# A change to a kernel

A Trainium2 kernel in raw Bass. Each change is traced through the code before it is run; then its result is given, and at the end why.

## The inputs

From the reference program:

~~~python
kernel_name = 'mk_vit_tower_d1_tok_img768_r4_1faef9'
~~~

The reference program's inputs, by name, type and shape:

~~~text
x: float32 [64, 12, 224, 224]
L0_tok_channel_weights: float32 [12, 192]
L0_attn_Wq: float32 [192, 192]
L0_attn_bq: float32 [192]
L0_attn_Wk: float32 [192, 192]
L0_attn_bk: float32 [192]
L0_attn_Wv: float32 [192, 192]
L0_attn_bv: float32 [192]
L0_ffn_w_router: float32 [4, 192]
L0_ffn_gamma1: float32 [192]
L0_ffn_beta1: float32 [192]
L0_ffn_w1: float32 [1344, 192]
L0_ffn_b1: float32 [1344]
L0_ffn_w2: float32 [384, 960]
L0_ffn_b2: float32 [384]
~~~

## The kernel

This version passes the check below. Parts that the changes do not touch are left out, as marked.

~~~python
from contextlib import ExitStack
import numpy as np
import concourse.bass as bass
from concourse import mybir
ALU = mybir.AluOpType
ACT = mybir.ActivationFunctionType
AX = mybir.AxisListType
F32 = mybir.dt.float32
F16 = mybir.dt.float16
C, SIDE, PATCH = 12, 224, 16
GRID = SIDE // PATCH
T = GRID * GRID
HT = T // 2
D = 192
DC = D // 2
E = 4
CAP = T // 2
H, DH = 12, 16
HID = 4 * D
F1 = HID + 3 * D
NF = HID // 128
Z = 2 * C + 1
ZS = Z + 1
U = E * ZS
GRP = 8
QUAD = 4
PAIR = 2
TILES = 3
PLANES = PAIR * C // TILES
PP = PLANES * GRID
XROW = PATCH * SIDE
NX = 3
NSTACK = 3
KS = 96
MISC = 4
ONE = 1
# ... lines 37 to 45 stand in the diff
for _name, _w in (("ident", 128), ("plane", TILES * PAIR * C), ("mask8", 128), ("one13", 128),
                  ("mask4", 4 * 32 + 4 * 5), ("col8", GRP), ("col4", QUAD), ("rep25", 128), ("rep13", 128),
                  ("rep12", 24), ("mask2", 24), ("emask", 2 * E), ("last", U), ("rowsel", GRID), ("half", 16)):
    CONST[_name] = (_at, _w)
    _at += _w
NCONST = _at
def constants():
    c = np.zeros((128, NCONST), np.float32)
    def put(name, a):
        a = np.asarray(a, np.float32)
        at, w = CONST[name]
        c[: a.shape[0], at:at + w] = a.reshape(a.shape[0], w)
    p, q = np.arange(128)[:, None], np.arange(128)[None, :]
    put("ident", p == q)
    plane = np.zeros((PP, TILES, PAIR * C))
    for t in range(TILES):
        for r in range(PP):
            plane[r, t, t * PLANES + r // GRID] = 1
    put("plane", plane)
    put("mask8", p // 16 == q // 16)
    put("one13", (p == q) & (p % 16 == 13))
    j = np.arange(148)[None, :]
    put("mask4", np.where(j < 128, p // 32 == j // 32, p // 32 == (j - 128) // 5))
    put("col8", p // 16 == np.arange(GRP)[None, :])
    put("col4", p // 32 == np.arange(QUAD)[None, :])
    put("rep25", (q % 32 == p)[:Z])
    put("rep13", (q % 16 == p)[:13])
    k = np.arange(24)
    put("rep12", (k[None, :] % 12 == np.arange(12)[:, None]))
    put("mask2", k[None, :] // 12 == k[:, None] // 12)
    d = np.arange(DC)[:, None, None] + DC * np.arange(2)[None, :, None]
    put("emask", d < (D >> (E - 1 - np.arange(E)))[None, None, :])
    put("last", (np.arange(U) % ZS == Z)[None, :])
    put("rowsel", p[:PP] % GRID == np.arange(GRID)[None, :])
    put("half", np.full((128, 16), -0.5))
    return c
PIECES = GRID // 2
ROUNDS = -(-CAP // 8)
AHEAD = 3
SETUP_TILES = 3
FC2 = 6
MIX_LAG = 5
def pooling(dg, m, at, more=True, turn=1.2, behind=3.5):
    ops = []
    for t in range(TILES):
        for p in range(PIECES):
            slot = at[PIECES * t + p]
            ops.append((slot, ("pool", dg, m, t, p)))
        ops.append((slot + 1, ("own_row", dg, m, t)))
        if more or TILES * m + t + NX < TILES * GRP // PAIR:
            ops.append((slot + 2, ("fetch", dg, m, t)))
    ops += [(slot + behind, ("planes", dg, m)), (slot + behind + turn, ("tok", dg, m))]
    return ops
def steadily(start, pace):
    return [start + pace * k for k in range(TILES * PIECES)]
def cost(table, ops):
    return sum(table.get(op[0], 0) for op in ops if op[0] != "fc2" or table is TENSOR or op[3] == FC2 - 1)
def evenly(plan, count, first, end, quiet=(0, 0)):
    room = [0 if quiet[0] <= k < quiet[1] else max(cost(TENSOR, plan[k]) - cost(VECTOR, plan[k]), 0.05)
            for k in range(first, end)]
    upto = np.concatenate([[0], np.cumsum(room)])
    want = (np.arange(count) + 0.5) / count * upto[-1]
    where = np.searchsorted(upto, want, side="right") - 1
    return [first + int(k) for k in where]
def rounds(plan, dg, at):
    credit, r = 0, 0
    while r < ROUNDS:
        credit = min(credit + cost(TENSOR, plan[at]) - cost(VECTOR, plan[at]), 2)
        if credit > 0:
            plan[at].append(("choose", dg, r))
            credit -= VECTOR["choose"]
            r += 1
        at += 1
    return at
def routing(dg, at):
    ops = [(at, ("take", dg)), (at + 1, ("norm1_scale", dg)), (at + 3.5, ("norm1", dg)),
           (at + 4.5, ("norm1_turn", dg)), (at + 5.5, ("norm1_key", dg)), (at + 6.5, ("own_image", dg, 0, 0))]
    at += 7.5
    for i in range(GRP):
        if i + 1 < GRP:
            ops.append((at + 1.2 * i, ("own_image", dg, i + 1, 0)))
        ops.append((at + 1.2 * i, ("first_max", dg, i)))
    at += 1.2 * GRP
    ops += [(at, ("shift1", dg)), (at + 1, ("shift1_turn", dg)), (at + 2, ("shift1_key", dg)),
            (at + 3, ("own_image", dg, 0, 1))]
    at += 4
    for i in range(GRP):
        slot = at + i + i // QUAD
        if i + 1 < GRP:
            ops.append((slot, ("own_image", dg, i + 1, 1)))
        ops.append((slot, ("first_exp", dg, i)))
    for q in range(GRP // QUAD):
        for k, name in enumerate(("first_mix", "stream", "stream_turn", "stream_norm")):
            ops.append((at + (QUAD + 1) * (q + 1) - 0.5 + (k + 0.3 if k else 0), (name, dg, q)))
    at += 14
    ops += [(at, ("gate_scale", dg)), (at + 2, ("gate_logits", dg)), (at + 5, ("gates", dg)),
            (at + 7, ("gate_rows", dg)), (at + 7.5, ("weigh", dg))]
    at += 8
    return ops, at
def choosing(dg, at):
    return [(at, ("chosen", dg)), (at + 0.5, ("spread", dg))]
def turning(dg, at):
    ops = [(at, ("turn_u", dg, 0)), (at + 0.5, ("turn_u", dg, 1)), (at + 1, ("project", dg, 0)), (at + 1.7, ("stack", dg, 0))]
    return ops + [(at + 1 + 0.5 * i, ("turn_u", dg, i)) for i in range(2, GRP)]
def in_slots(ops):
    return [(int(np.floor(slot)), op) for slot, op in sorted(ops, key=lambda o: o[0])]
def in_order(ops):
    return [op for _, op in sorted(ops, key=lambda o: o[0])]
def prologue():
    front = []
    pieces = TILES * PIECES
    for m in range(GRP // PAIR):
        for slot, op in pooling(0, m, steadily(pieces * m, 1), True, 1.2 if m == GRP // PAIR - 1 else 7, 2.2):
            if op[0] not in ("pool", "fetch") or (op[0] == "pool" and TILES * m + op[3] >= SETUP_TILES) \
                    or (op[0] == "fetch" and TILES * m + op[3] >= SETUP_TILES):
                front.append((slot, op))
    end = pieces * GRP // PAIR + 3
    first, at = routing(0, end)
    front += first + [(at + 0.5 * r, ("choose", 0, r)) for r in range(ROUNDS)]
    front += [(end + 34.5, ("fuse", 0, 0)), (at - 4.5, ("fuse", 0, 1)), (at + 0.2, ("fuse", 0, 2))]
    front += choosing(0, at + 0.5 * ROUNDS + 1)
    front += pooling(1, 0, steadily(end + 9, 0.95))
# ... lines 168 to 173 stand in the diff
    return sum(plan, [])
def opening(dg, tail):
    plan = []
    last = GRP - 1
    for i in range(GRP):
        ops = []
        plan.append(ops)
        if i == 5:
            ops.append(("gate8", dg))
        if i == 0:
            ops += [("project", dg, 1), ("stack", dg, 1)]
        if i == 3:
            ops.append(("project", dg, 2))
        ops.append(("hidden", dg, i))
        if tail:
            if i == 0:
                ops.append(("mix", dg - 1, last, H // QUAD - 1))
            if i == 1:
                ops += [("norm_turn", dg - 1, last, half) for half in range(2)]
            if i == 2:
                ops.append(("norm_back", dg - 1, last))
            if 2 <= i < 2 + FC2 // 2:
                ops += [("fc2", dg - 1, last, k) for k in range(2 * (i - 2), 2 * (i - 2) + 2)]
        if i == 1:
            ops.append(("values", dg, 0))
        if 1 <= i < 7:
            ops += [("peak", dg, 0, h) for h in range(2 * (i - 1), 2 * (i - 1) + 2)]
        if i == 5:
            ops.append(("shift", dg, 0, 0))
    ops.append(("shift", dg, 0, 1))
    return plan
RESIDUAL = {(0, 5): 0, (0, 8): 1, (1, 5): 2, (1, 8): 3, (2, 5): 4, (2, 8): 5, (3, 11): 6, (4, 2): 7}
TAKE = 25
VECTOR = {"peak": 0.52, "choose": 1.05, "first_max": 0.52, "take": 0.9, "norm1_scale": 0.9, "norm1": 0.8, "shift1": 1,
          "stream": 0.9, "stream_norm": 1.2, "gate_scale": 0.2, "gate_logits": 1.8, "gates": 2, "gate_rows": 0.4,
          "weigh": 0.6, "chosen": 0.3, "spread": 2.2, "project": 1.3, "norm_turn": 0.65, "fc2": 0.75, "gate8": 1.2, "tok": 0.25}
TENSOR = {"peak": 0.35, "score": 0.35, "mix": 0.65, "fc2": 0.89, "hidden": 2, "project": 1.33, "values": 0.66,
          "residual": 0.66, "norm_turn": 0.4, "norm_back": 0.34, "shift": 0.2, "turn_u": 0.18, "planes": 1, "tok": 0.15,
          "first_max": 0.66, "first_exp": 0.66, "first_mix": 0.7, "stream": 0.25, "stream_turn": 0.2,
          "stream_norm": 0.5, "norm1_turn": 0.2, "norm1_key": 0.35, "shift1_turn": 0.2, "shift1_key": 0.35}
def body(pool_next, with_next):
    plan = []
    for i in range(GRP):
        fill = [[] for h in range(H)]
        if i:
            fill[2] = [("shift", 0, i, 1)] + fill[2]
            for half in range(2):
                fill[2 + half] = [("norm_turn", 0, i - 1, half)] + fill[2 + half]
            fill[5] = [("norm_back", 0, i - 1)] + fill[5]
            for k in range(FC2):
                fill[4 + k] = [("fc2", 0, i - 1, k)] + fill[4 + k]
        for h in range(H):
            if (i, h) in RESIDUAL:
                fill[h] = fill[h] + [("residual", 0, RESIDUAL[i, h])]
        if i + 1 < GRP:
            fill[8] = [("shift", 0, i + 1, 0)] + fill[8]
            fill[11] = [("values", 0, i + 1)] + fill[11]
        if i + 2 < GRP:
            fill[3 if i else 0].append(("stack", 0, i + 2))
        if i + 3 < GRP:
            fill[10] = [("project", 0, i + 3)] + fill[10]
        for h in range(H):
            ops = []
            plan.append(ops)
            if i + 1 < GRP:
                ops.append(("peak", 0, i + 1, h))
            ops.append(("score", 0, i, h))
            ops += fill[h]
            if h in (MIX_LAG, QUAD + MIX_LAG):
                ops.append(("mix", 0, i, h // QUAD - 1))
            if i and h == MIX_LAG - 4:
                ops.append(("mix", 0, i - 1, H // QUAD - 1))
    if not with_next:
        plan.append([("mix", 0, GRP - 1, H // QUAD - 1)])
        plan.append([("norm_turn", 0, GRP - 1, half) for half in range(2)])
        plan.append([("norm_back", 0, GRP - 1)])
        plan.append([("fc2", 0, GRP - 1, k) for k in range(FC2)])
        return sum(plan, [])
    plan += opening(1, True)
    front, at = routing(1, TAKE)
    for slot, op in in_slots(front):
        plan[slot].append(op)
    quiet = (int(at), H * GRP)
    at = rounds(plan, 1, int(at))
    for slot, op in in_slots(choosing(1, at + 1) + turning(1, at + 4)):
        plan[slot].append(op)
    pieces = TILES * PIECES
    at = evenly(plan, pieces * (GRP // PAIR - AHEAD), 0, TAKE - 4)
    front = []
    for m in range(AHEAD, GRP // PAIR):
        front += pooling(1, m, at[pieces * (m - AHEAD):], pool_next)
    if pool_next:
        at = evenly(plan, pieces * AHEAD, TAKE + 1, len(plan) - 3, quiet)
        for m in range(AHEAD):
            front += pooling(2, m, at[pieces * m:])
    for slot, op in in_slots(front):
# ... lines 270 to 289 left out
ONE_BANK = {"planes", "tok", "norm1_turn", "norm1_key", "first_max", "shift1_turn", "shift1_key", "first_exp",
            "first_mix", "stream", "stream_turn", "stream_norm", "gate_rows", "chosen", "turn_u", "residual", "values",
            "shift", "norm_turn", "norm_back"}
def plan_ring(ops):
    place, count, closed_at, open_ = {}, [0] * MISC, [-MISC + s for s in range(MISC)], set()
    for n, op in enumerate(ops):
        opens, closes = ring_of(op)
        for key in opens:
            free = [s for s in range(MISC) if s not in open_]
# ... lines 299 to 312 left out
def link_count(op):
    if op[0] == "choose" and op[2] == ROUNDS - 1:
        return 4
    return LINKS.get(op[0], 0)
def bass_vit_tower(nc, x, cw, Wq, bq, Wk, bk, Wv, bv, w_router, gamma, beta, w1, b1, w2, b2, consts, out):
# ... lines 318 to 324 left out
    with ctx:
        def sb(name, shape, dt=F32):
            return ctx.enter_context(nc.sbuf_tensor(name, shape, dt))
        def sem(name):
            return ctx.enter_context(nc.semaphore(name))
# ... lines 330 to 333 left out
        ident = const("ident")
# ... lines 335 to 373 left out
        both = sb("both", [HT, NRES * 2 * D + 2 * GRP * U])
# ... lines 375 to 385 left out
        M = sb("M", [U, F1])
        w2T = sb("w2T", [128, NF + 2, D])
        banks = [ctx.enter_context(nc.psum_tensor(f"bank{b}", [128, 512], F32)) for b in range(8)]
        score_ps = banks[0:2]
        peak_ps = banks[2:4]
        misc_ps = banks[4:8]
# ... lines 392 to 431 left out
        late_full, late_free = sem("late_full"), sem("late_free")
# ... lines 433 to 437 left out
        su_dve, su_pe, su_act, g_zero = sem("su_dve"), sem("su_pe"), sem("su_act"), sem("g_zero")
        bias_in = sem("bias_in")
        misc_full = [sem(f"misc_full{s}") for s in range(MISC)]
        misc_free = [sem(f"misc_free{s}") for s in range(MISC)]
# ... lines 442 to 478 left out
        class At:
            def __init__(self, section, g):
# ... lines 481 to 484 left out
                self.base = [sum(rings[s][1][k] for s in before) for k in range(MISC)]
# ... lines 486 to 493 left out
        def run(eng, steps):
            def walk(section, g):
                at = At(section, g)
                for op in sections[section]:
                    if op[0] in steps:
                        steps[op[0]](at, g + op[1], *op[1:])
                    at.links += link_count(op)
            walk("pro", 0)
            for g in range(NG - 2):
                walk("loop", g)
            walk("pen", NG - 2)
            walk("last", NG - 1)
# ... lines 506 to 522 left out
        for c in range(2):
            for f0 in range(0, 11, 4):
                fs = range(f0, min(f0 + 4, 11))
                end = min(128 * (fs[-1] + 1), F1)
                late_turns.append(([(w1_in[0:min(128, F1 - 128 * f), f, DC * c:DC * c + DC], 128 * (f - f0),
                                min(128, F1 - 128 * f), DC) for f in fs], w1T[:, c, 128 * f0:end]))
# ... lines 529 to 536 left out
        def _(sp):
# ... lines 538 to 540 left out
            for m, w in enumerate((Wq, Wk, Wv)):
                sp.dma_start(wa_in[:, m, :, :], w.rearrange("(o p) d -> p o d", p=DC)).then_inc(w_in, 16)
            sp.dma_start(cw_in[:, :], cw).then_inc(w_in, 16)
            for m, b in enumerate((bq, bk)):
# ... lines 545 to 551 left out
            for m, b in enumerate((gamma, beta)):
# ... lines 553 to 564 left out
            sp.wait_ge(late_free, len(late_turns))
# ... lines 566 to 573 left out
            def stack(at, G_, dg, i):
# ... lines 575 to 577 left out
                if i >= NSTACK:
                    for half in range(2):
                        sp.wait_ge(score_full[half], 6 * (n_ - NSTACK) + 6)
                for blk, (qp, kp) in enumerate(((0, 0), (0, 1), (1, 0))):
                    for m, st, part in ((0, qs, qp), (1, ks, kp)):
                        sp.dma_start(st[DH * blk:DH * blk + DH, s, :, :].rearrange("d (c h) t -> d c (h t)", c=2),
                                     qk_dram[i % 2, m, part].rearrange("c d w -> d c w")) \
                            .then_inc(stack_in[s], 16)
            def shift(at, G_, dg, i, part):
                n_ = G_ * GRP + i
                sp.wait_ge(shift_ready, 2 * n_ + part + 1)
                sp.dma_start(qs[KS:KS + 1, i % NSTACK, 6 * part:6 * part + 6, :],
                             shiftT[:, part, :]).then_inc(shift_in[part], 16)
            def fc2(at, G_, dg, i, k):
                if k == FC2 - 1:
                    n_ = G_ * GRP + i
                    sp.wait_ge(fin_ready, n_ + 1 + ONE)
                    sp.dma_start(out[bass.ds(n_, 1)].rearrange("a (h p) d -> p (a h) d", p=HT),
                                 fin[:, i % 2, :, :]).then_inc(out_done[i % 2], 16)
            run(sp, {"project": project, "stack": stack, "shift": shift, "fc2": fc2})
            for s in range(2):
                sp.wait_ge(out_done[s], 16 * B // 2 + ONE)
        @block.tensor
        def _(pe):
            pe.wait_ge(cst_in, 16)
            pe.wait_ge(w_in, 16 * W_LOADS)
            for n_, (parts, dst) in enumerate(turns):
                if n_ == 4:
                    pe.wait_ge(su_dve, 1)
                if n_ == NT - 1:
                    pe.wait_ge(turn_free, 5)
                    for m in range(2):
                        for c in range(2):
                            for d in range(2):
                                mm = pe.matmul(banks[0][0:DC, 12 * (2 * m + c):12 * (2 * m + c) + 12],
                                               wa_T[:, m, d, DC * c:DC * c + DC], cwcT[:, d, C:2 * C],
                                               start=(d == 0), stop=(d == 1))
                    mm.then_inc(su_pe, 1)
                    for d in range(2):
                        mm = pe.matmul(banks[1][0:Z, 0:D], cwcT[:, d, :], wa_T[:, 2, d, :],
                                       start=(d == 0), stop=(d == 1))
                    mm.then_inc(su_pe, 1)
                    pe.wait_ge(su_dve, 3)
                if n_ >= MISC:
                    pe.wait_ge(turn_free, n_ - MISC + 1)
                for src, at_, r, w in parts:
                    mm = pe.transpose(misc_ps[n_ % MISC][0:w, at_:at_ + r], src, ident[0:r, 0:r])
                mm.then_inc(turn_full, 1)
            pe.wait_ge(turn_free, NT)
            pe.wait_ge(su_act, 1)
            for c in range(2):
                mm = pe.matmul(banks[2][0:13, 0:13], QKp[:, 0, c, :], QKp[:, 1, c, :],
                               start=(c == 0), stop=(c == 1))
            mm.then_inc(su_pe, 1)
            for c in range(2):
                mm = pe.matmul(banks[3][0:Z, 0:Z], GcT[:, c, :], GcT[:, c, :], start=(c == 0), stop=(c == 1))
            mm.then_inc(su_pe, 1)
            for c in range(2):
                mm = pe.matmul(banks[0][0:Z, 64:64 + E], GcT[:, c, :], RT[:, c, :],
                               start=(c == 0), stop=(c == 1))
            mm.then_inc(su_pe, 1)
            pe.wait_ge(su_dve, 4)
            pe.matmul(banks[1][:, 0:128], const("rep13", 13), A_rep[:, :, :].rearrange("p a b -> p (a b)"),
                      start=True, stop=True).then_inc(su_pe, 1)
            pe.matmul(banks[2][:, 128:276], const("rep25", Z), S_rep[:, :], start=True, stop=True) \
                .then_inc(su_pe, 1)
            pe.matmul(banks[3][:, 128:128 + D], const("rep25", Z), Gc, start=True, stop=True) \
                .then_inc(su_pe, 1)
            pe.matmul(banks[0][0:24, 128:152], const("rep12", C), S12[:, :], start=True, stop=True) \
                .then_inc(su_pe, 1)
            pe.wait_ge(su_dve, 6)
            pe.wait_ge(zeroed, 1)
            def ring(at, *key):
                slot, k = at.uses(key)
                pe.wait_ge(misc_free[slot], k)
                return misc_ps[slot], misc_full[slot]
            def fuse(at, G_, dg, part):
                if part < 2:
                    if part == 0:
                        pe.wait_ge(w12_in, 16 * W12_LOADS)
# ... lines 658 to 667 stand in the diff
                for n4, (f, end) in enumerate(M_PARTS):
                    o = banks[n4][0:U, 0:end - f]
                    for c in range(2):
                        pe.matmul(o, L[:, c, :, :].rearrange("p e z -> p (e z)"), w1T[:, c, f:end],
# ... lines 672 to 677 stand in the diff
                for t in range(TILES):
                    mm = pe.matmul(ps[0:PAIR * C, 0:T],
                                   const("plane", PP)[:, PAIR * C * t:PAIR * C * t + PAIR * C],
                                   spread_p[:, t, :, :].rearrange("p a b -> p (a b)"),
                                   start=(t == 0), stop=(t == TILES - 1))
                mm.then_inc(full, 1)
            def tok(at, G_, dg, m):
                ps, full = ring(at, "tok", (dg, m))
                pe.wait_ge(planes_out, 4 * G_ + m + 1)
                for h in range(2):
                    mm = pe.matmul(ps[0:HT, 48 * h:48 * h + 48], planesT[:, HT * h:HT * h + HT], WI[:, :],
                                   start=True, stop=True)
                mm.then_inc(full, 1)
            def turn_x(at, key, ready, n_):
                ps, full = ring(at, *key)
                pe.wait_ge(ready, n_)
                for h in range(2):
                    mm = pe.transpose(ps[:, HT * h:HT * h + HT], x_tok[:, h, :, :], ident[0:HT, 0:HT])
                mm.then_inc(full, 1)
            def norm1_turn(at, G_, dg):
                turn_x(at, ("norm1_turn", (dg,)), a_ready, G_ + 1)
            def norm1_key(at, G_, dg):
                ps, full = ring(at, "norm1_key", (dg,))
                pe.wait_ge(aT_ready, 2 * G_ + 1)
                pe.matmul(ps[:, 0:T], Abd[:, 0, :], aT[:, :], start=True, stop=True).then_inc(full, 1)
            def first_max(at, G_, dg, i):
                ps, full = ring(at, "first_max", (dg, i))
                pe.wait_ge(tm_ready, 2 * GRP * G_ + i + 1)
                for h in range(2):
                    mm = pe.matmul(ps[0:HT, T * h:T * h + T], tm[:, i % 2, HT * h:HT * h + HT], aT[:, :],
                                   start=True, stop=True)
                mm.then_inc(full, 1)
            def shift1_turn(at, G_, dg):
                turn_x(at, ("shift1_turn", (dg,)), x_ready, G_ + 1)
            def shift1_key(at, G_, dg):
                ps, full = ring(at, "shift1_key", (dg,))
                pe.wait_ge(aT_ready, 2 * G_ + 2)
                pe.matmul(ps[:, 0:T], Abd[:, 1, :], xT[:, :], start=True, stop=True).then_inc(full, 1)
            def first_exp(at, G_, dg, i):
                ps, full = ring(at, "first_exp", (dg, i))
                pe.wait_ge(tm_ready, 2 * GRP * G_ + GRP + i + 1)
                for h in range(2):
                    mm = pe.matmul(ps[0:HT, T * h:T * h + T], aT[:, HT * h:HT * h + HT], tm[:, i % 2, :],
                                   start=True, stop=True)
                mm.then_inc(full, 1)
            def first_mix(at, G_, dg, q):
                ps, full = ring(at, "first_mix", (dg, q))
                pe.wait_ge(P1_ready, GRP * G_ + QUAD * q + QUAD)
                for h in range(2):
                    for j in range(QUAD):
                        mm = pe.matmul(ps[32 * j:32 * j + 32, 0:T], a_tok[:, h, QUAD * q + j, :], P1[:, j, h, :],
                                       start=(h == 0), stop=(h == 1))
                        if h == 1:
                            mm.then_inc(mixed1, 1)
            def stream(at, G_, dg, q):
                ps, full = ring(at, "stream", (dg, q))
                pe.wait_ge(uT_ready, 2 * G_ + q + 1)
                for h in range(2):
                    mm = pe.transpose(ps[0:HT, 128 * h:128 * h + 128], uT[:, HT * h:HT * h + HT], ident)
                mm.then_inc(full, 1)
            def stream_turn(at, G_, dg, q):
                ps, full = ring(at, "stream_turn", (dg, q))
                pe.wait_ge(z_ready, 2 * G_ + q + 1)
                for h in range(2):
                    mm = pe.transpose(ps[:, HT * h:HT * h + HT], z_tok[:, h, QUAD * q:QUAD * q + QUAD, :],
                                      ident[0:HT, 0:HT])
                mm.then_inc(full, 1)
            def stream_norm(at, G_, dg, q):
                ps, full = ring(at, "stream_norm", (dg, q))
                pe.wait_ge(zT_ready, 2 * G_ + q + 1)
                for h in range(2):
                    mm = pe.matmul(ps[0:HT, 148 * h:148 * h + 148], zT[:, q, HT * h:HT * h + HT], WR[:, :],
                                   start=True, stop=True)
                mm.then_inc(full, 1)
            def gate_rows(at, G_, dg):
                ps, full = ring(at, "gate_rows", (dg,))
                pe.wait_ge(prob_ready, G_ + 1)
                for h in range(2):
                    mm = pe.transpose(ps[0:GRP * E, HT * h:HT * h + HT], prob[:, h, :], ident[0:HT, 0:HT])
                mm.then_inc(full, 1)
            def chosen(at, G_, dg):
# ... lines 759 to 761 left out
                for h in range(2):
                    mm = pe.transpose(ps[0:HT, 32 * h:32 * h + 32], rows[:, HT * h:HT * h + HT],
                                      ident[0:32, 0:32])
                mm.then_inc(full, 1)
            def turn_u(at, G_, dg, i):
                ps, full = ring(at, "turn_u", (dg, i))
                pe.wait_ge(u_ready, G_ + 1)
                for h in range(2):
                    mm = pe.transpose(ps[0:U, HT * h:HT * h + HT],
                                      u_tok[:, GRP * h + i, :, :], ident[0:HT, 0:HT])
# ... lines 772 to 778 left out
            def hidden(at, G_, dg, i):
                if at.section == "pro":
                    pe.wait_ge(su_act, 2)
# ... lines 782 to 790 left out
            def project(at, G_, dg, i):
                if at.section == "pro":
                    pe.wait_ge(su_act, 2)
                pe.wait_ge(UT_ready, GRP * G_ + i + 1)
                for n_, m in enumerate("qk"):
                    ps, full = ring(at, m, (dg, i))
                    for c in range(2):
                        f = HID + D * n_ + DC * c
                        mm = pe.matmul(ps[0:DC, T * c:T * c + T], M[:, f:f + DC], UT[:, i, :],
                                       start=True, stop=True)
                    mm.then_inc(full, 1)
            def values(at, G_, dg, i):
                ps, full = ring(at, "values", (dg, i))
                for h in range(2):
                    mm = pe.matmul(ps[0:HT, D * h:D * h + D], UT[:, i, HT * h:HT * h + HT],
                                   M[:, HID + 2 * D:F1], start=True, stop=True)
                mm.then_inc(full, 1)
            def peak(at, G_, dg, i, h):
                s = h % 2
                if h == 0:
                    pe.wait_ge(stack_in[i % NSTACK], 96 * (len(range(i % NSTACK, GRP, NSTACK)) * G_ + i // NSTACK + 1))
                pe.wait_ge(peak_free[s], 6 * (GRP * G_ + i) + h // 2 + ONE)
                for q in range(2):
                    mm = pe.matmul(peak_ps[s][0:HT, T * q:T * q + T],
                                   qs[0:KS, i % NSTACK, h, HT * q:HT * q + HT], ks[0:KS, i % NSTACK, h, :],
                                   start=True, stop=True)
                mm.then_inc(peak_full[s], 1)
            def shift(at, G_, dg, i, part):
                ps, full = ring(at, "shift", (dg, i, part))
                pe.wait_ge(peaks_ready, 2 * (GRP * G_ + i) + part + 1)
                for q in range(2):
                    mm = pe.transpose(ps[0:6, HT * q:HT * q + HT], peaks[:, part, q, :], ident[0:HT, 0:HT])
                mm.then_inc(full, 1)
            def score(at, G_, dg, i, h):
                s = h % 2
                if h % 6 == 0:
                    pe.wait_ge(shift_in[h // 6], 16 * (GRP * G_ + i + 1) + ONE)
                pe.wait_ge(score_free[s], 6 * (GRP * G_ + i) + h // 2 + ONE)
                for k in range(2):
                    mm = pe.matmul(score_ps[s][0:HT, T * k:T * k + T],
                                   ks[:, i % NSTACK, h, HT * k:HT * k + HT], qs[:, i % NSTACK, h, :],
                                   start=True, stop=True)
                mm.then_inc(score_full[s], 1)
            def mix(at, G_, dg, i, c):
                ps, _ = ring(at, "O", (dg, i, c))
                if c == 0:
                    pe.wait_ge(vals_ready, GRP * G_ + i + 1)
                for s in range(2):
                    pe.wait_ge(score_free[s], 6 * (GRP * G_ + i) + 2 * c + 2 + ONE)
                for q in range(2):
                    for j in range(QUAD):
                        h = QUAD * c + j
                        mm = pe.matmul(ps[32 * j:32 * j + 32, 0:T], vals[:, i % 2, q, h, :], Pb[:, (H * i + h) % NP, q, :],
                                       start=(q == 0), stop=(q == 1))
                        if q == 1:
                            mm.then_inc(mixed, 1)
            def norm_turn(at, G_, dg, i, half):
                ps, full = ring(at, "norm_turn", (dg, i, half))
                pe.wait_ge(oT_ready, 3 * (GRP * G_ + i + 1))
                for c in range(3):
                    mm = pe.transpose(ps[0:HT, 128 * c:128 * c + 128], oT[:, c, HT * half:HT * half + HT], ident)
                mm.then_inc(full, 1)
            def norm_back(at, G_, dg, i):
                ps, full = ring(at, "norm_back", (dg, i))
                pe.wait_ge(on_ready, 2 * (GRP * G_ + i + 1) + ONE)
                for c in range(2):
                    for half in range(2):
                        mm = pe.transpose(ps[0:DC, T * c + HT * half:T * c + HT * half + HT],
                                          on_tok[:, half, DC * c:DC * c + DC], ident[0:HT, 0:HT])
                mm.then_inc(full, 1)
            def fc2(at, G_, dg, i, k):
                slot, n_ = at.uses(("B", (dg, i)))
                if k == 0:
                    pe.wait_ge(misc_free[slot], n_)
                h, parts = k // 3, range(NF + 2)[3 * (k % 3):3 * (k % 3) + 3]
                if k == 2:
                    pe.wait_ge(onT_ready, GRP * G_ + i + 1)
                for f in parts:
                    w = 128 if f < NF else DC + f - NF
                    lhs = hid[:, i, f, HT * h:HT * h + HT] if f < NF else onT[0:w, f - NF, HT * h:HT * h + HT]
                    mm = pe.matmul(misc_ps[slot][0:HT, D * h:D * h + D], lhs, w2T[0:w, f, :],
# ... lines 872 to 878 stand in the diff
                     "chosen": chosen, "turn_u": turn_u, "residual": residual, "hidden": hidden,
                     "project": project, "values": values, "peak": peak, "shift": shift, "score": score,
                     "mix": mix, "norm_turn": norm_turn, "norm_back": norm_back, "fc2": fc2})
        @block.scalar
        def _(act):
            act.dma_start(xt[:, 0, :], x_tile(0, 0)).then_inc(x_in[0], 16)
            act.wait_ge(w_in, 16 * W_LOADS)
            for t in range(1, NX):
                act.dma_start(xt[:, t, :], x_tile(0, t)).then_inc(x_in[t], 16)
            act.wait_ge(pooled, 1)
            act.dma_start(xt[:, 0, :], x_tile(0, NX)).then_inc(x_in[0], 16)
            for n_, (parts, dst) in enumerate(turns):
                if n_ == NT - 1:
                    act.wait_ge(su_pe, 1)
                    act.copy(QKp[:, :, :, 0:12], banks[0][0:DC, 0:48].rearrange("p (m c k) -> p m c k", m=2, c=2)) \
                        .then_inc(su_act, 1)
                act.wait_ge(turn_full, n_ + 1)
                rows_ = parts[0][3]
                cols = parts[-1][1] + parts[-1][2]
                src = misc_ps[n_ % MISC][0:rows_, 0:cols]
                if len(dst.shape) == 3:
                    src = src.rearrange("p (c e) -> p c e", c=2)
                act.copy(dst, src).then_inc(turn_free, 1)
            def fuse(at, G_, dg, part):
                if part < 2:
# ... lines 904 to 910 stand in the diff
                    dst, src = M[:, f:end], banks[n4][0:U, 0:end - f]
                    if f == HID:
                        dst = dst.rearrange("u (n d h) -> u n h d", d=DH, h=H // 2)
                        src = src.rearrange("u (n h d) -> u n h d", d=DH, h=H // 2)
                    last = act.copy(dst, src)
                last.then_inc(su_act, 1)
            def ring(at, *key):
                slot, k = at.uses(key)
                act.wait_ge(misc_full[slot], k + 1)
                return misc_ps[slot], misc_free[slot]
            def fetch(at, G_, dg, m, t):
                n_ = TILES * m + t
                act.wait_ge(pooled, 12 * G_ + n_ + 1)
                over, n_ = divmod(n_ + NX, TILES * GRP // PAIR)
                act.dma_start(xt[:, n_ % NX, :], x_tile(G_ + over, n_)).then_inc(x_in[n_ % NX], 16)
            def planes(at, G_, dg, m):
                ps, free = ring(at, "planes", (dg, m))
                evac(planesT[:, :], ps[0:PAIR * C, 0:T], free, planes_out, 4 * G_ + m + 1)
            def evac(dst, src, free, ready, n_):
                act.copy(dst, src).then_inc(ready, 1)
                act.wait_ge(ready, n_)
                act.sem_inc(free, 1)
            def norm1_turn(at, G_, dg):
                ps, free = ring(at, "norm1_turn", (dg,))
                evac(aT[:, :], ps[:, 0:T], free, aT_ready, 2 * G_ + 1)
            def norm1_key(at, G_, dg):
                ps, free = ring(at, "norm1_key", (dg,))
                evac(tT[:, :], ps[:, 0:T], free, tT_ready, 2 * G_ + 1)
            def shift1_turn(at, G_, dg):
                ps, free = ring(at, "shift1_turn", (dg,))
                evac(xT[:, :], ps[:, 0:T], free, aT_ready, 2 * G_ + 2)
            def shift1_key(at, G_, dg):
                ps, free = ring(at, "shift1_key", (dg,))
                act.wait_ge(tm_ready, 2 * GRP * G_ + GRP)
                evac(tT[:, :], ps[:, 0:T], free, tT_ready, 2 * G_ + 2)
            def first_exp(at, G_, dg, i):
                ps, free = ring(at, "first_exp", (dg, i))
                act.activation(P1[:, i % QUAD, :, :].rearrange("p a b -> p (a b)"), ps[0:HT, 0:2 * T], ACT.Exp,
                               scale=float(D) ** -0.5).then_inc(P1_ready, 1)
                act.wait_ge(P1_ready, GRP * G_ + i + 1)
                act.sem_inc(free, 1)
            def first_mix(at, G_, dg, q):
                slot, k = at.uses(("first_mix", (dg, q)))
                act.wait_ge(mixed1, GRP * G_ + QUAD * q + QUAD)
                act.sem_inc(misc_full[slot], 1)
                ps, free = ring(at, "first_mix", (dg, q))
                evac(uT[:, :], ps[:, 0:T], free, uT_ready, 2 * G_ + q + 1)
            def stream_turn(at, G_, dg, q):
                ps, free = ring(at, "stream_turn", (dg, q))
                evac(zT[:, q, :], ps[:, 0:T], free, zT_ready, 2 * G_ + q + 1)
            def gate_exp(at, G_, dg):
                act.wait_ge(gates_in, G_ + 1)
                act.activation(soft[:, 1, :], soft[:, 0, :], ACT.Exp).then_inc(gates_exp, 1)
            def residual(at, G_, dg, i):
                ps, free = ring(at, "residual", (dg, i))
                act.wait_ge(fin_ready, GRP * G_ + max(i - NRES + 1, 0) + ONE)
                for h in range(2):
                    last = act.activation(resid[:, i % NRES, h, :], ps[0:HT, D * h:D * h + D], ACT.Identity,
                                          bias=lg[:, h, i, 4:5], scale=var[:, 5, GRP * h + i:GRP * h + i + 1])
                last.then_inc(resid_ready, 1)
                act.wait_ge(resid_ready, GRP * G_ + i + 1)
                act.sem_inc(free, 1)
            def values(at, G_, dg, i):
                ps, free = ring(at, "values", (dg, i))
                evac(vals[:, i % 2, :, :, 0:DH], ps[0:HT, 0:2 * D].rearrange("p (a h d) -> p a h d", a=2, d=DH),
                     free, vals_ready, GRP * G_ + i + 1)
            def turn_u(at, G_, dg, i):
                ps, free = ring(at, "turn_u", (dg, i))
                evac(UT[:, i, :], ps[0:U, 0:T], free, UT_ready, GRP * G_ + i + 1)
            def hidden(at, G_, dg, i):
                for b in range(NF // 2):
                    ps, free = ring(at, "hid", (dg, i, b))
                    act.activation(hid[:, i, 2 * b:2 * b + 2, :].rearrange("p a b -> p (a b)"),
                                   ps[:, 0:2 * T], ACT.Gelu).then_inc(free, 1)
            def project(at, G_, dg, i):
                n_ = GRP * G_ + i
                act.wait_ge(qk_out, 16 * n_ + ONE)
                for m in range(2):
                    slot, k = at.uses(("qk"[m], (dg, i)))
                    act.wait_ge(misc_full[slot], k + 1)
                    act.copy(qk16[:, m, 0, :, :].rearrange("p c t -> p (c t)"), misc_ps[slot][0:DC, 0:2 * T]) \
                        .then_inc(hi_ready, 1)
            def shift(at, G_, dg, i, part):
                n_ = GRP * G_ + i
                ps, free = ring(at, "shift", (dg, i, part))
                act.wait_ge(shift_in[part], 16 * n_ + ONE)
                evac(shiftT[:, part, :], ps[0:6, 0:T], free, shift_ready, 2 * n_ + part + 1)
# ... lines 998 to 1015 left out
            run(act, {"fuse": fuse, "fetch": fetch, "planes": planes, "norm1_turn": norm1_turn,
                      "norm1_key": norm1_key, "shift1_turn": shift1_turn, "shift1_key": shift1_key,
# ... lines 1018 to 1022 left out
        def _(dve):
# ... lines 1024 to 1045 left out
            def fuse(at, G_, dg, part):
                if part == 0:
# ... lines 1048 to 1050 left out
            def tok(at, G_, dg, m):
                ps, free = ring(at, "tok", (dg, m))
                dve.tensor_copy(tok_raw[:, m, :], ps[0:HT, 0:96]).then_inc(free, 1)
            def take(at, G_, dg):
                slot, k_ = at.uses(("tok", (dg, GRP // PAIR - 1)))
# ... lines 1056 to 1155 left out
            def choose(at, G_, dg, r):
                settled(dve)
                chain(at, dve.max(top8[:, :], rows[:, :]))
                if r == ROUNDS - 1:
# ... lines 1160 to 1162 left out
                if r == ROUNDS - 1:
# ... lines 1164 to 1206 left out
            def peak(at, G_, dg, i, h):
# ... lines 1208 to 1210 left out
                dve.tensor_reduce(peaks[:, h // 6, :, h % 6],
                                  peak_ps[s][0:HT, 0:2 * T].rearrange("p (q k) -> p q k", q=2),
# ... lines 1213 to 1268 left out
            done(dve.tensor_tensor(G, G, banks[1][0:Z, 0:D], ALU.add))
# ... lines 1270 to 1275 left out
            dve.tensor_copy(A_rep[:, :, 0:13], banks[2][0:13, 0:13].unsqueeze(1).broadcast_to([13, 8, 13]))
            dve.tensor_scalar(S_rep[:, 0:128].rearrange("p (a b) -> p a b", a=4)[:, :, 0:Z],
                              banks[3][0:Z, 0:Z].unsqueeze(1).broadcast_to([Z, 4, Z]), 1.0 / D, None, ALU.mult)
            dve.tensor_scalar(S12[:, :].rearrange("p (a b) -> p a b", a=2),
                              banks[3][0:C, 0:C].unsqueeze(1).broadcast_to([C, 2, C]), 1.0 / D, None, ALU.mult)
            dve.tensor_copy(S_rep[:, 128:148].rearrange("p (a b) -> p a b", a=4)[:, :, 0:E],
                            banks[0][0:Z, 64:64 + E].unsqueeze(1).broadcast_to([Z, 4, E]))
# ... lines 1283 to 1295 left out
            done(dve.tensor_tensor(Abd[:, 0, :], banks[1][:, 0:128], const("mask8"), ALU.mult))
            dve.tensor_tensor(Abd[:, 1, :], Abd[:, 0, :], const("one13"), ALU.add)
            dve.tensor_tensor(WR[:, :], banks[2][:, 128:276], const("mask4"), ALU.mult)
            for j in range(QUAD):
                dve.tensor_scalar(G4[:, j, :], banks[3][:, 128:128 + D], const("col4")[:, j:j + 1], None,
                                  ALU.mult)
            dve.tensor_tensor(WI[:, 0:24], banks[0][0:24, 128:152], const("mask2", 24), ALU.mult)
            dve.tensor_copy(WI[:, 24:48], ident[0:24, 0:24]).then_inc(su_dve, 1)
            run(dve, {"fuse": fuse, "pool": pool, "tok": tok, "take": take, "norm1_scale": norm1_scale, "norm1": norm1,
# ... lines 1305 to 1309 left out
        def _(pool_e):
# ... lines 1311 to 1352 left out
            run(gp, {"own_row": own_row, "norm1_scale": norm1_scale, "gate_scale": gate_scale,
# ... lines 1354 to 1373 left out
~~~

## The check

Each version is built for the chip and then run in the instruction-level simulator with its race detector on. The run must end, and the outputs must be finite and agree with the reference within bounds. A version can fail by a data race, a semaphore race, a deadlock, NaN or inf, wrong values, a read of memory that it has not written, or a refusal by the build. The simulator fills memory that was never written with NaN and refuses most reads of bytes that still belong to an earlier tile.

## Change 1, to the kernel above

~~~diff
--- before.py
+++ after.py
@@ -37,9 +37,12 @@
 W_LOADS = 15
 W12_LOADS = 5
 NP = 8
+WARM = (50, 36, 70, 30)
 NRES = 5
 REPLACED = -1.0
 LATE_W1 = 6
+LATE_BANKS = 3
+SPARE = (392, 512)
 M_PARTS = ((0, HID // 2), (HID // 2, HID), (HID, HID + 2 * D), (HID + 2 * D, F1))
 CONST = {}
 _at = 0
@@ -168,6 +171,7 @@
     late = pooling(1, 1, steadily(end + 29, 0.65))
     front += [(at + 0.5 * ROUNDS + 1.7 + 0.5 * (op[0] == "tok") if op[0] in ("planes", "tok") else slot, op)
               for slot, op in late]
+    front += [(slot, ("warm", k, WARM[k])) for k, slot in enumerate((end + 4.4, end + 18.05, at - 1.05, at + 0.5 * ROUNDS + 0.9))]
     plan = [in_order(front + turning(0, at + 0.5 * ROUNDS + 3))] + opening(0, False)
     for slot, op in in_slots(pooling(1, 2, steadily(1, 0.24))):
         plan[min(slot, len(plan) - 1)].append(op)
@@ -658,10 +662,10 @@
                     else:
                         pe.wait_ge(su_dve, 7)
                     for n_ in range(LATE_W1 * part, LATE_W1 if part == 0 else len(late_turns)):
-                        if n_ >= MISC:
-                            pe.wait_ge(late_free, n_ - MISC + 1)
+                        if n_ >= LATE_BANKS:
+                            pe.wait_ge(late_free, n_ - LATE_BANKS + 1)
                         for src, at_, r, w in late_turns[n_][0]:
-                            mm = pe.transpose(banks[n_ % MISC][0:w, at_:at_ + r], src, ident[0:r, 0:r])
+                            mm = pe.transpose(banks[n_ % LATE_BANKS][0:w, at_:at_ + r], src, ident[0:r, 0:r])
                         mm.then_inc(late_full, 1)
                     return
                 pe.wait_ge(late_free, len(late_turns))
@@ -672,6 +676,12 @@
                                   start=(c == 0), stop=False)
                     mm = pe.matmul(o, const("last", 1), b1_in[:, f:end], start=False, stop=True)
                 mm.then_inc(su_pe, 1)
+            def warm(at, G_, part, n_):
+                if part == 3:
+                    pe.wait_ge(su_act, 2)
+                for k in range(n_):
+                    pe.matmul(peak_ps[1][:, SPARE[0]:SPARE[1]], ident, ident[:, 0:SPARE[1] - SPARE[0]],
+                              start=True, stop=True)
             def planes(at, G_, dg, m):
                 ps, full = ring(at, "planes", (dg, m))
                 pe.wait_ge(masked, 4 * G_ + m + 1)
@@ -872,7 +882,7 @@
                                    start=(f == 0), stop=(f == NF + 1))
                 if k == FC2 - 1:
                     mm.then_inc(misc_full[slot], 1)
-            run(pe, {"fuse": fuse, "planes": planes, "tok": tok, "norm1_turn": norm1_turn, "norm1_key": norm1_key,
+            run(pe, {"warm": warm, "fuse": fuse, "planes": planes, "tok": tok, "norm1_turn": norm1_turn, "norm1_key": norm1_key,
                      "first_max": first_max, "shift1_turn": shift1_turn, "shift1_key": shift1_key,
                      "first_exp": first_exp, "first_mix": first_mix, "stream": stream,
                      "stream_turn": stream_turn, "stream_norm": stream_norm, "gate_rows": gate_rows,
@@ -904,7 +914,7 @@
                     for n_ in range(LATE_W1 * part, LATE_W1 if part == 0 else len(late_turns)):
                         parts, dst = late_turns[n_]
                         act.wait_ge(late_full, n_ + 1)
-                        act.copy(dst, banks[n_ % MISC][0:parts[0][3], 0:parts[-1][1] + parts[-1][2]]).then_inc(late_free, 1)
+                        act.copy(dst, banks[n_ % LATE_BANKS][0:parts[0][3], 0:parts[-1][1] + parts[-1][2]]).then_inc(late_free, 1)
                     return
                 act.wait_ge(su_pe, 10)
                 for n4, (f, end) in enumerate(M_PARTS):
~~~

### Trace

1. Hunks in order.
 - Constants: adds `WARM`, `LATE_BANKS = 3`, `SPARE = (392, 512)`.
 - `prologue`: adds four ops `("warm", k, WARM[k])` at slots end+4.4, end+18.05, at-1.05 and at+0.5*ROUNDS+0.9.
 - PE `fuse`: the late transposes go to `banks[n_ % 3]` instead of `banks[n_ % 4]`, with the `late_free` wait value and its guard adjusted.
 - PE `warm`: writes `peak_ps[1][:, 392:512]`, which is bank 3, reads `ident`; part 3 waits `su_act` for 2.
 - PE `run` table: adds the name.
 - ACT `fuse`: reads `banks[n_ % LATE_BANKS]`.

2. Late ring. PE waits `late_free >= n_ - LATE_BANKS + 1` from n_ = 3. Turn 3 goes to bank 0 and waits for 1, that is, for the ACT copy of turn 0, which was in bank 0. Turn 4 goes to bank 1 and waits for 2. Turn 6, the first of part 1 since `LATE_W1` = 6, goes to bank 0 and waits for 4, the copy of turn 3. The last turn N-1 waits for N-3, the copy of turn N-4, three back and in the same bank. ACT waits `late_full >= n_ + 1` and reads `banks[n_ % LATE_BANKS]`, the same bank. Both sides use the same modulus and increment once per turn, so the totals for `sp.wait_ge(late_free, len(late_turns))` and PE's `pe.wait_ge(late_free, len(late_turns))` do not move. At the boundary of the parts, turn 6's wait of 4 needs only part-0 copies, and ACT performs those in its own part 0. No cycle arises, and a bank is rewritten only after its copy has completed.

3. Is the call signature right? `steps[op[0]](at, g + op[1], *op[1:])` with op = ("warm", 3, 30) calls `warm(at, 3, 3, 30)`: G_ = 3 is unused, part = 3, n_ = 30. The parameters are four and fit. `link_count` returns `LINKS.get(op[0], 0)`, and the printed `cost` uses a default of 0. `ring_of` lies in left-out lines; how it treats an op name it does not know is not shown, though `fuse`, `pool` and `fetch` are likewise absent from `ONE_BANK`. Engines other than PE skip the op by `if op[0] in steps`.

4. Is the operand legal? `ident` is [128, 128] fp32 and the moving operand `ident[:, 0:120]` is [128, 120]. The output is [128, 120] fp32 at bytes 1568 to 2048, so it ends exactly at the bank's end. The Trainium skill's PSUM page limits one matmul output to one bank, and this one stays inside. `ident` is loaded before `pe.wait_ge(cst_in, 16)` passes, at the head of the PE block.

5. Slot order in the prologue. pieces = 21, so end = 21*4+3 = 87. Routing adds 7.5 + 9.6 + 4 + 14 + 8 = 43.1, so at = end+43.1. ROUNDS = ceil(98/8) = 13. Hence warm 0 is at end+4.4, warm 1 at end+18.05, fuse 0 at end+34.5, fuse 1 at end+38.6, warm 2 at end+42.05, fuse 2 at end+43.3, warm 3 at end+50.5, and `chosen` at end+50.6. All are inside `plan[0]`, sorted by `in_order`; `opening(0, False)`, with the first peaks, comes after.

6. Do warm 0, 1 or 2 meet another engine in bank 3? Setup readers of bank 3 are the DVE reads of `banks[3][0:Z, 0:Z]`, `banks[3][0:C, 0:C]` and `banks[3][:, 128:128 + D]` for `G4`. PE passes `pe.wait_ge(su_dve, 6)` before `run`; the printed last setup write ends `.then_inc(su_dve, 1)` after the `G4` loop. Some `su_dve` increments stand in left-out lines, so the number is not countable directly. A second support exists: by warm 0, PE has run `planes` for m = 0 to 3 (last at 83+2.2 = 85.2, against 91.4), with `pe.wait_ge(masked, 4 * G_ + m + 1)` following pools of tiles 3 and above, which the DVE `run` performs after its setup. VectorE is in-order, so the setup reads have ended. Warm 0 is ordered after them.

7. Does a late transpose or its ACT copy still use bank 3? Before the change turn 3 landed there; now n_ % 3 never gives 3. So warm 2, between fuse 1 and fuse 2, cannot collide with an ACT copy in flight. This is what the ring shrink provides.

8. Fuse 2 writes `banks[3][0:104, 0:192]` for the last entry of `M_PARTS`, with groups opened and closed within the loop. Could a warm `start=True` clear bits mid-group? The page on PSUM says such a matmul clears a whole bank over the quadrants. PE issues matmuls in order, warm 2 is before the group and warm 3 after its `stop`. No group is open in bank 3 across either, and the columns 0:192 keep their data because only bits are cleared.

9. Warm 3 against ACT's reading of bank 3. ACT copies banks[0..3] in n4 order and ends `last.then_inc(su_act, 1)`. `su_act` took 1 from the `QKp` copy, so it is 2 only once the bank-3 copy is done; ScalarE is strict FIFO. Warm 3 waits `pe.wait_ge(su_act, 2)`, so there is no same-bank conflict with those reads.

10. Could that wait deadlock? ACT's fuse 2 needs `act.wait_ge(su_pe, 10)`, raised by PE's fuse 2 at end+43.3, ahead of warm 3. `warm` does not touch `su_pe`. ACT's steps before its fuse 2 correspond to PE ops of slot below end+43.3; late `planes` and `tok` were already moved to at+8.2 and beyond, behind warm 3 on every engine. DVE's `choose` rounds end at end+49.1 and use `rows`, not new PE work. Nothing ahead of ACT's fuse 2 needs a PE op behind warm 3, so the wait ends.

11. Peaks afterwards. `peak` writes `peak_ps[1][0:HT, 0:392]` and DVE reads `0:2 * T` = 0:392; warm's columns begin at 392. The first peak follows warm 3 on PE in order, and DVE reads bank 3 only after `peak_full`, incremented by a later matmul. MATMULs complete in program order, so the warm writes have ended by then. Later sections hold no warm op, so the loop never meets one.

12. Values: nothing reads columns 392:512 of bank 3 after warm. The late copies have the same sources and destinations as before.

13. Weighing. The riskiest new access is warm 3's write to bank 3 beside ACT's copy of `M`; `pe.wait_ge(su_act, 2)` closes it. The next is warm 0 beside DVE's setup reads, closed by `pe.wait_ge(su_dve, 6)` and the `masked` waits. What remains uncertain is in unseen lines such as `ring_of`. The forecast is that the check is passed.

Verdict before the run: it passes the check (chance of passing: 92 in 100).

### Result

The version passed the check. It also gave the right result on a Trainium2 chip.

## Why change 1 passed

A near version failed with a data race:

~~~text
PsumBankConflict: PSUM bank conflict (core 0): Activation READ(bank3) and the earlier PE WRITE(bank3) both use PSUM bank 3, partitions 0-31, and nothing orders them: the earlier instruction is PE instruction #346 and engine Activation is only synchronized with PE instructions through #337.
Prior Instruction I-1647 :  PE Matmult out=[dt.float32@bank3_set+392:[[512, 128], [1, 120]]] in=[dt.float32@cst_set:[[1062, 128], [1, 120]], dt.float32@cst_set:[[1062, 128], [1, 128]]] start_tensor_calc=True stop_tensor_calc=True tile_size=(128, 128) tile_position=(0, 0) 
[cut]
~~~

From that version to this one:

~~~diff
--- before.py
+++ after.py
@@ -38,5 +38,5 @@
 W12_LOADS = 5
 NP = 8
-WARM = (50, 36, 70, 44)
+WARM = (50, 36, 70, 30)
 NRES = 5
 REPLACED = -1.0
@@ -172,6 +172,5 @@
     front += [(at + 0.5 * ROUNDS + 1.7 + 0.5 * (op[0] == "tok") if op[0] in ("planes", "tok") else slot, op)
               for slot, op in late]
-    front += [(slot, ("warm", n_)) for slot, n_ in ((end + 4.4, WARM[0]), (end + 18.05, WARM[1]), (at - 1.05, WARM[2]),
-                                                    (at + 0.5 * ROUNDS + 0.9, WARM[3]))]
+    front += [(slot, ("warm", k, WARM[k])) for k, slot in enumerate((end + 4.4, end + 18.05, at - 1.05, at + 0.5 * ROUNDS + 0.9))]
     plan = [in_order(front + turning(0, at + 0.5 * ROUNDS + 3))] + opening(0, False)
     for slot, op in in_slots(pooling(1, 2, steadily(1, 0.24))):
@@ -678,5 +677,7 @@
                     mm = pe.matmul(o, const("last", 1), b1_in[:, f:end], start=False, stop=True)
                 mm.then_inc(su_pe, 1)
-            def warm(at, G_, n_):
+            def warm(at, G_, part, n_):
+                if part == 3:
+                    pe.wait_ge(su_act, 2)
                 for k in range(n_):
                     pe.matmul(peak_ps[1][:, SPARE[0]:SPARE[1]], ident, ident[:, 0:SPARE[1] - SPARE[0]],
~~~

The tightest place is bank 3 just after fuse part 2. ACT copies `banks[n4][0:U, 0:end - f]` into `M`; for the last part that is bank 3, columns 0:192. PE may meanwhile run ahead into the fourth warm batch, writing columns 392:512 of that bank. The columns are disjoint, but the PSUM skill page says a TensorE write beside a ScalarE read of one bank and quadrant collides even then, and the message enforces this for partitions 0-31.

`act.wait_ge(su_pe, 10)` orders ACT after the fuse matmuls, not before later PE work. `if part == 3:` with `pe.wait_ge(su_act, 2)` supplies the missing order: the second `su_act` increment sits on the last of ACT's copies, the bank-3 one.

The near version lacked that wait. Its message names a PE write at `bank3_set+392` of `[1, 120]`, PE #346, with Activation synchronized only through #337. The batch is not named. It is very likely the fourth: the first three precede fuse part 2 on PE, so ACT's wait covers them. The differing lines pass `k` as `part` and add the wait; whether the cut of that batch from 44 to 30 matters alone was not run.

The trace in hindsight. The forecast was right. Step 9 decided it: `su_act` gets 1 from the `QKp` copy and 2 from the last `M` copy, so warm 3 follows ACT's bank-3 read. The slots of steps 5 and 10 recount correctly: fuse 2 at end+43.3, last `choose` at end+49.1, warm 3 at end+50.5.

Step 12 is false in one clause: the late copies keep their destinations, but not their sources, since ACT now reads `banks[n_ % LATE_BANKS]` (turn 3 from bank 0, no longer from bank 3, as step 7 says). The values are the same because PE writes the same bank, so the verdict does not rest on it. 

Steps 3 and 6 rested partly on left-out lines (`ring_of`; some `su_dve` and `masked` increments), as did the `peak_full` wait in step 11. The pass settles for the simulator that the build accepts `warm` and that no race or deadlock arises. The right result on the chip was reported separately.

To carry over. When filler matmuls are added to a PSUM bank, check by bank and quadrant, not by column, that every other engine's access to that bank, read or write, is ordered with the filler, here by waits: an earlier one is waited for by the PE before the filler issues, and a later one comes behind a wait for the filler or a later matmul.
